# A change to a kernel

A Trainium2 kernel in raw Bass for eight cores. Each change is traced through the code before it is run; then its result is given, and at the end why.

## The inputs

From the reference program:

~~~python
kernel_name = 'mk_hybrid_d2_jaxref_r8_0025a0'
~~~

The reference program's inputs, by name, type and shape, before any split over the cores:

~~~text
L0_attn_a_x: float32 [4, 512, 128]
L0_attn_a_Wq: float32 [128, 128]
L0_attn_a_bq: float32 [128]
L0_attn_a_Wk: float32 [128, 128]
L0_attn_a_bk: float32 [128]
L0_attn_a_Wv: float32 [128, 128]
L0_attn_a_bv: float32 [128]
L0_attn_a_Wo: float32 [128, 128]
L0_attn_a_bo: float32 [128]
L0_attn_b_w_cq: float32 [128, 96]
L0_attn_b_g_qnorm: float32 [96]
L0_attn_b_w_dq_nope: float32 [96, 512]
L0_attn_b_w_dq_rope: float32 [96, 1024]
L0_attn_b_w_ckv: float32 [128, 32]
L0_attn_b_g_kvnorm: float32 [32]
L0_attn_b_w_dk_nope: float32 [32, 512]
L0_attn_b_w_dv: float32 [32, 512]
L0_attn_b_w_krope: float32 [128, 64]
L0_attn_b_w_imp: float32 [128, 1]
L0_attn_b_w_selk: float32 [128, 1536]
L0_attn_b_w_selv: float32 [128, 512]
L0_attn_b_w_wink: float32 [128, 1536]
L0_attn_b_w_winv: float32 [128, 512]
L0_attn_b_w_gate: float32 [128, 3]
L0_attn_b_w_proj: float32 [512, 128]
L0_ffn_n1_w: float32 [128]
L0_ffn_n2_w: float32 [128]
L0_ffn_wq: float32 [128, 128]
L0_ffn_wk: float32 [128, 128]
L0_ffn_wv: float32 [128, 128]
L0_ffn_wo: float32 [128, 128]
L0_ffn_qn_w: float32 [8]
L0_ffn_kn_w: float32 [8]
L0_ffn_gate_w: float32 [4, 128]
L0_ffn_e0_up: float32 [256, 128]
L0_ffn_e0_down: float32 [128, 256]
L0_ffn_e1_w1: float32 [256, 128]
L0_ffn_e1_w2: float32 [256, 128]
L0_ffn_e1_down: float32 [128, 256]
L0_ffn_e2_l1: float32 [256, 128]
L0_ffn_e2_l2: float32 [256, 256]
L0_ffn_e2_l3: float32 [256, 256]
L0_ffn_e2_l4: float32 [128, 256]
L0_ffn_e3_down: float32 [128, 128]
L0_ffn_e3_up: float32 [256, 128]
L0_ffn_e3_out: float32 [128, 256]
L1_attn_a_Wq: float32 [128, 128]
L1_attn_a_bq: float32 [128]
L1_attn_a_Wk: float32 [128, 128]
L1_attn_a_bk: float32 [128]
L1_attn_a_Wv: float32 [128, 128]
L1_attn_a_bv: float32 [128]
L1_attn_a_Wbeta: float32 [128, 128]
L1_attn_a_bbeta: float32 [128]
L1_attn_a_Walpha: float32 [128, 128]
L1_attn_a_balpha: float32 [128]
L1_attn_b_w_qkv: float32 [128, 3072]
L1_attn_b_w_gates: float32 [128, 16]
L1_attn_b_w_out: float32 [1024, 128]
L1_ffn_weight: float32 [128, 128]
L1_ffn_bias: float32 [128]
~~~

## The kernel

This version passes the check below. Parts that the changes do not touch are left out, as marked.

~~~python
from contextlib import ExitStack
import numpy as np
from concourse import mybir
F32 = mybir.dt.float32
BF16 = mybir.dt.bfloat16
ALU = mybir.AluOpType
ACT = mybir.ActivationFunctionType
AX = mybir.AxisListType
P = 128
BATCH, SEQ, D = 4, 512, 128
CORES = 8
NT = SEQ // P
# ... lines 13 to 37 left out
    at, out = 0, {}
    for name, rows, cols in table:
# ... lines 40 to 72 left out
def ln_scalar(act, m, s, tiles=NT):
# ... lines 74 to 82 left out
def linear_attention(nc, m, x, weights, tables):
# ... lines 84 to 87 left out
    with ExitStack() as ctx:
# ... lines 89 to 92 left out
        with nc.Block() as block:
# ... lines 94 to 104 left out
            def _(pe):
# ... lines 106 to 118 left out
                for t in range(NT):
                    pe.matmul(m.ps[1 + t][:, 0:384], m.YT[:, t * P:(t + 1) * P], m.w["a_wqkv"],
                              start=False, stop=True, skip_group_check=True).then_inc(s["proj"], 1)
                def turn(g):
                    for k, pad in enumerate((m.Kp, m.Qp)):
# ... lines 124 to 130 left out
                        mm.then_inc(s["turned"], 1)
                def scores(g):
                    pe.wait_ge(s["laid"], 2 * g + 2)
                    if g:
                        pe.wait_ge(s["masked"], 4 * g)
# ... lines 136 to 140 left out
                    mm.then_inc(s["scores"], 1)
# ... lines 142 to 151 left out
                def values(g):
# ... lines 153 to 159 left out
                    pe.wait_ge(s["masked"], 4 * g + 4)
# ... lines 161 to 165 left out
                    mm.then_inc(s["numden"], 1)
# ... lines 167 to 171 left out
                for g in range(NG):
# ... lines 173 to 177 left out
                    if g + 2 == NG:
                        pe.wait_ge(s["laid"], 2 * NG)
                        for t in range(NT):
                            pe.matmul(m.ps[7][:, t * P:(t + 1) * P], m.ones[0:1, 0:P],
                                      m.w["a_brow"][:, 384:512], start=(t == 0), stop=False,
                                      skip_group_check=True)
# ... lines 184 to 187 left out
            def _(act):
# ... lines 189 to 199 left out
                def lay(g):
                    act.wait_ge(s["turned"], 2 * g + 1)
                    act.copy(keys_of(g), m.ps[6][:]).then_inc(s["laid"], 1)
                    act.wait_ge(s["turned"], 2 * g + 2)
# ... lines 204 to 211 left out
            def _(dve):
# ... lines 213 to 235 left out
                def masks(g):
                    if g >= 2:
                        dve.wait_ge(s["numden"], g - 1)
# ... lines 239 to 243 left out
                    dve.wait_ge(s["scores"], g + 1)
                    for j in range(4):
                        dve.tensor_tensor(weights_of(g, j).rearrange("p (c i) -> p c i", c=NT),
                                          m.ps[j][:].rearrange("p (c i) -> p c i", c=NT),
                                          m.t["upto"].unsqueeze(1).to_broadcast([P, NT, P]),
                                          ALU.mult).then_inc(s["masked"], 1)
# ... lines 250 to 269 left out
                pool.tensor_copy(m.identb[:], m.t["ident"])
# ... lines 271 to 282 left out
def take_numden(act, m, s, g):
    act.wait_ge(s["numden"], g + 1)
    act.copy(m.Aall[:, g, :], m.ps[5][:]).then_inc(s["numden_out"], 1)
def invert(dve, m, s, g, eps=0.0):
    dve.wait_ge(s["numden_out"], g + 1)
    if g:
        dve.wait_ge(s["normed"], g)
    dve.transpose(m.R[:], m.Aall[:, g, :]).then_inc(s["den_turned"], 1)
    dve.wait_ge(s["den_turned"], g + 1)
    dens, small = m.R[:].rearrange("p (n r) -> p n r", r=32)[:, :, 8], m.g16b[:]
    if eps:
        dve.tensor_scalar(small, dens, eps, None, ALU.add).then_inc(s["den_eps"], 1)
        dve.wait_ge(s["den_eps"], g + 1)
        dens = small
    dve.reciprocal(small, dens).then_inc(s["rden"], 1)
def widen(engine, m, s, g):
    engine.wait_ge(s["rden"], g + 1)
    engine.tensor_copy(m.A[:].rearrange("p (n r) -> p n r", r=32), m.g16b[:].unsqueeze(2).to_broadcast([P, 16, 32])
                       ).then_inc(s["rden_wide"], 1)
def turn_back(dve, m, s, g):
    dve.wait_ge(s["rden_wide"], g + 1)
    dve.transpose(m.R[:], m.A[:]).then_inc(s["spread"], 1)
def scale_nums(engine, m, s, g):
    engine.wait_ge(s["spread"], g + 1)
    engine.tensor_tensor(m.Aall[:, g, :], m.Aall[:, g, :], m.R[:], ALU.mult).then_inc(s["normed"], 1)
# ... lines 308 to 314 left out
def project(pe, m, s, bank, weights, started=False):
    for g in range(NG):
        pe.wait_ge(s["normed"], g + 1)
# ... lines 318 to 326 left out
HEAD_COLS = 1280
def unit_cols(u):
    return sum(WIDTH[kt] for kt, _ in UNITS[u])
def score_max(pe, m, q, k, before, done, tiles=range(NT), places=range(NT), bank_of=lambda m, place: m.ps[place % 2]):
    for place in places:
        before(place)
        i = tiles[place]
        bank = bank_of(m, place)
        pe.matmul(bank[:, 0:(i + 1) * P], q[:, i * P:(i + 1) * P], k[:, 0:(i + 1) * P],
                  start=True, stop=False, skip_group_check=True)
        pe.matmul(bank[:, i * P:(i + 1) * P], m.identb[:], m.mask_qk[:], start=False, stop=True,
                  skip_group_check=True).then_inc(done, 1)
def score_unit(pe, m, q, k, u, bank, done):
    for n, (kt, at) in enumerate(UNITS[u]):
        pe.matmul(bank[:, at:at + WIDTH[kt]], k[:, kt * P:(kt + 1) * P], q[:, kt * P:SEQ],
                  start=(n == 0), stop=False, skip_group_check=True)
        mm = pe.matmul(bank[:, at:at + P], m.identb[:], m.mask_kq[:], start=False, stop=True,
                       skip_group_check=True)
# ... lines 345 to 347 left out
def rms_scalar_sum(act, m, s, after=None):
# ... lines 349 to 356 left out
def rms_vector(dve, m, s):
# ... lines 358 to 360 left out
    dve.reciprocal(m.rstd[:], m.std[:]).then_inc(s["sq_rstd"], 1)
# ... lines 362 to 365 left out
def rms_tensor(pe, m, s, bank):
    for t in range(NT):
        pe.wait_ge(s["h_ready"], t + 1)
        pe.transpose(m.ps[bank][:, t * P:(t + 1) * P], m.H[:, t, :], m.ident).then_inc(s["h_turned"], 1)
# ... lines 370 to 390 left out
TURNS = head_turns()
# ... lines 392 to 398 left out
def maxima_at(n):
    early = {-1: [0, 1, 2], 0: [3], 1: [4, 5]}
    return early[n] if n in early else [n + LOOK_AHEAD] if n + LOOK_AHEAD < 16 else []
def ffn_attention(nc, m):
# ... lines 403 to 410 left out
    probs = m.big[:].rearrange("p (n c) -> p n c", c=HEAD_COLS)
# ... lines 412 to 415 left out
    with ExitStack() as ctx:
# ... lines 417 to 420 left out
        with nc.Block() as block:
# ... lines 422 to 441 left out
            def _(pe):
# ... lines 443 to 448 left out
                def turn(i):
                    what, pair, _ = TURNS[i]
# ... lines 451 to 460 left out
                    mm.then_inc(s["turned"], 1)
# ... lines 462 to 475 left out
                def second(n, units):
                    wait_laid(pe, s, TURN_AT["max", n // 2])
                    for u in units:
                        if 3 * n + u >= 2:
                            pe.wait_ge(s["probs"], 3 * n + u - 1)
                        score_unit(pe, m, queries[:, n // 2, :], keys[:, n, :], u, m.ps[2 + (3 * n + u) % 2], s["scores"])
                def values(g, tiles):
                    if g:
                        pe.wait_ge(s["numden_out"], g)
                    for kt in tiles:
                        pe.wait_ge(s["probs"], 12 * g + 10 + [kt in [i for i, _ in unit] for unit in UNITS].index(True))
# ... lines 487 to 490 left out
                    if NT - 1 in tiles:
                        mm.then_inc(s["numden"], 1)
# ... lines 493 to 521 left out
            def _(act):
# ... lines 523 to 526 left out
                for half in range(2):
# ... lines 528 to 534 left out
                    act.wait_ge(s["head_mean"], half + 1)
                    act.activation(m.hstd[:, r], m.hmean[:, r], ACT.Sqrt).then_inc(s["head_std"], 1)
                warm(act, m, ACT.Exp)
                def lay(i):
                    what, pair, _ = TURNS[i]
                    act.wait_ge(s["turned"], i + 1)
# ... lines 541 to 569 left out
                for n in range(16):
                    for u in range(3):
                        act.wait_ge(s["scores"], 3 * n + u + 1)
                        act.activation(probs[:, n % 6, UNIT_AT[u]:UNIT_AT[u] + unit_cols(u)],
                                       m.ps[2 + (3 * n + u) % 2][:, 0:unit_cols(u)], ACT.Exp, scale=scale
                                       ).then_inc(s["probs"], 1)
# ... lines 576 to 585 left out
            def _(dve):
# ... lines 587 to 597 left out
                dve.reciprocal(roots, roots).then_inc(s["ln_rstd"], 1)
# ... lines 599 to 603 left out
                def head_sums(half):
# ... lines 605 to 609 left out
                    dve.wait_ge(s["head_sum"], 2 * half + 2)
                    dve.tensor_scalar(m.hmean[:, r], flat(m.hsum)[:, r], 0.125, FFN_EPS, ALU.mult, ALU.add
                                      ).then_inc(s["head_mean"], 1)
                def norm_heads(half):
                    r = slice(64 * half, 64 * half + 64)
                    dve.wait_ge(s["head_std"], half + 1)
                    dve.reciprocal(flat(m.hsum)[:, r], m.hstd[:, r]).then_inc(s["head_rstd"], 1)
                    dve.wait_ge(s["head_rstd"], half + 1)
                    for t in (2 * half, 2 * half + 1):
                        dve.wait_ge(s["vcopy"], t + 1)
                        dve.tensor_tensor(qk[:, :, t, :, :],
                                          m.ps[1 + t][:, 0:256].rearrange("p (n j d) -> p n j d", j=2, d=8),
                                          m.hsum[:, t, :].rearrange("p (n j) -> p n j", j=2).unsqueeze(3)
                                          .to_broadcast([P, 16, 2, 8]), ALU.mult).then_inc(s["normed_qk"], 1)
# ... lines 624 to 630 left out
                def split(n, part):
# ... lines 632 to 637 left out
                    dve.tensor_copy(hi_q, q.unsqueeze(2).to_broadcast([P, rows, 3, 8])).then_inc(s["hi_q"], 1)
# ... lines 639 to 667 left out
                for n in range(16):
# ... lines 669 to 672 left out
                    for i, (what, pair, after) in enumerate(TURNS):
                        if after == n and LAID[i] != "laid":
                            dve.wait_ge(s["turned"], i + 1)
# ... lines 676 to 707 left out
def experts(nc, m, quantize_weight):
    with ExitStack() as ctx:
        s, used = sems(nc, ctx, "moe", RMS_SEMS + "gate_sum logits gmax gshift gexp gsum grec probs gt "
                       "eq eqlow rank_terms rank kept topsum topeps toprec weights hidden_sum hidden gated out_sum "
                       "mixed residual chain weight_ready weight_turned weight_laid")
        with nc.Block() as block:
# ... lines 714 to 717 left out
            def _(pe):
# ... lines 719 to 723 left out
                for n, (name, sources, w, at, func) in enumerate(HIDDEN):
# ... lines 725 to 738 left out
                    while outs and outs[0][0] == n:
# ... lines 740 to 747 left out
                        for t in range(NT):
# ... lines 749 to 751 left out
                            mm = pe.matmul(m.ps[6 + done % 2][:, r], m.hid[:, TILE[b], r],
                                           m.w[w][:, P:256], start=False, stop=True,
                                           skip_group_check=True)
                        mm.then_inc(s["out_sum"], 1)
                        done += 1
                if quantize_weight:
                    pe.wait_ge(s["weight_ready"], 1)
                    pe.wait_ge(s["hidden"], len(HIDDEN))
                    pe.transpose(m.ps[0][:, 0:P], m.PT[:, 0, P:2 * P], m.ident).then_inc(s["weight_turned"], 1)
# ... lines 761 to 779 left out
            def _(dve):
# ... lines 781 to 794 left out
                dve.reciprocal(m.g4b[:], m.g4[:]).then_inc(s["grec"], 1)
                dve.wait_ge(s["grec"], 1)
                dve.tensor_tensor(te(m.g16), te(m.g16b), over(m.g4b[:]), ALU.mult
                                  ).then_inc(s["probs"], 1)
                dve.wait_ge(s["probs"], 1)
# ... lines 800 to 822 left out
                dve.reciprocal(m.g4b[:], m.g4[:]).then_inc(s["toprec"], 1)
# ... lines 824 to 888 left out
for at, item in enumerate(maxima(0)):
# ... lines 890 to 906 left out
def latent_attention(nc, m, mw):
    scale = 96 ** -0.5
    X = m.banks[:, 0:4, :]
    with ExitStack() as ctx:
# ... lines 911 to 950 left out
        with nc.Block() as block:
# ... lines 952 to 982 left out
            def _(pe):
# ... lines 984 to 986 left out
                def put(item):
# ... lines 988 to 1010 left out
                    elif kind == "before":
# ... lines 1012 to 1014 left out
                        for t in range(1, NT):
                            mm = pe.matmul(bank[:, t:4], m.ones[:], m.small[:, 20:24 - t], start=False, stop=True,
                                           skip_group_check=True)
# ... lines 1018 to 1028 left out
                    elif kind == "max":
# ... lines 1030 to 1039 left out
                        cols = (i + 1) * P
# ... lines 1041 to 1044 left out
                        mm = pe.matmul(tiles[:, :, i * P:cols], m.identb[:],
                                       m.mask_qk[:].unsqueeze(1).to_broadcast([P, len(heads), P]), start=False, stop=True,
                                       skip_group_check=True)
# ... lines 1048 to 1069 left out
                def scores(n, u, parts):
                    g, x = QUADS[n]
                    if 0 in parts:
                        if 3 * n + u:
                            pe.wait_ge(s["probs"], exps_count(n, u) - 2)
# ... lines 1075 to 1089 left out
                    if 3 in parts:
                        mm.then_inc(s["scores"], 1)
                def values(n, u, tiles, last):
# ... lines 1093 to 1097 left out
                    if n and u == 0:
                        pe.wait_ge(s["num_out"], n)
                        pe.wait_ge(s["den_out"], n)
                    v = m.V1 if x == LATENT else m.VW
                    for kt in tiles:
                        at = dict(UNITS[u])[kt]
                        for bank in (4, 5) if n == LAST else (4,):
                            for j in range(4):
                                mm = pe.matmul(m.ps[bank][32 * j:32 * j + 32, kt * P:SEQ],
                                               v[:, kt, 4 * g + j, :] if bank == 4 else m.ones[:, 0:32],
                                               m.probs[u][:, j, at:at + WIDTH[kt]], start=(kt == 0), stop=(kt == 2),
                                               skip_group_check=True)
                    if last:
                        mm.then_inc(s["read"], 1)
                def denominators(n):
                    pe.wait_ge(s["summed"], 3 * n + 3)
                    for j in range(4):
                        mm = pe.matmul(m.ps[5][32 * j:32 * j + 32, P:SEQ], m.ones[:, 0:32], m.den_sum[:, j, P:SEQ],
                                       start=True, stop=True, skip_group_check=True)
                    mm.then_inc(s["read"], 1)
# ... lines 1118 to 1122 left out
                def latents():
# ... lines 1124 to 1142 left out
                    mm.then_inc(s["turned"], 1)
# ... lines 1144 to 1184 left out
                pe.wait_ge(s["probs"], exps_count(n, 2))
                for g in range(NG):
                    pe.wait_ge(s["normed"], min(2 * g + 2, n))
# ... lines 1188 to 1193 left out
                for t in range(NT):
                    mm = pe.matmul(m.ps[0][:, t * P:(t + 1) * P], m.nums[n % 2][:, t * P:(t + 1) * P],
                                   m.w["m_proj"][:, 3 * P:4 * P], start=False, stop=True,
                                   skip_group_check=True)
                mm.then_inc(s["out_sum"], 1)
            @block.scalar
            def _(act):
# ... lines 1201 to 1253 left out
                def exponentials(n, u):
                    act.wait_ge(s["scores"], scores_count(n, u))
# ... lines 1256 to 1258 left out
                    cols = unit_cols(u)
                    for j in (0, 2):
                        act.activation(m.probs[u][:, j:j + 2, 0:cols], X[:, j:j + 2, 0:cols], ACT.Exp, scale=scale
                                       ).then_inc(s["probs"], 1)
                def take_num(n):
                    act.wait_ge(s["read"], 3 * n + 3)
                    if n >= 2:
                        act.wait_ge(s["normed"], n - 1)
                    act.copy(m.nums[n % 2], m.ps[4]).then_inc(s["num_out"], 1)
# ... lines 1268 to 1282 left out
                act.wait_ge(s["turned"], 1)
                act.activation(m.NCT, m.ps[7][:], ACT.Copy, scale=m.w["m_gqkv"]).then_inc(s["laid"], 1)
                warm(act, m, ACT.Exp)
                for item in OPENING:
                    if not by_vector(item):
                        if item == ("v1", 0):
                            act.wait_ge(s["gates"], 1)
# ... lines 1290 to 1322 left out
            def _(dve):
                def take(item):
                    kind, bank = item[0], ring(item)
                    wait_filled(dve, item)
                    if kind in ("q", "win"):
# ... lines 1328 to 1332 left out
                        done = dve.tensor_tensor(m.R2[part], bank, m.t["rope_s"], ALU.mult)
# ... lines 1334 to 1363 left out
                    elif kind == "vs":
                        done = dve.scalar_tensor_tensor(
# ... lines 1366 to 1384 left out
                def invert(n):
                    dve.wait_ge(s["read"], 3 * n + 3)
                    if n:
                        dve.wait_ge(s["spread"], n)
                    dve.transpose(m.turned, m.ps[5]).then_inc(s["den_out"], 1)
                    dve.wait_ge(s["den_out"], n + 1)
                    dens = m.turned.rearrange("p (n r) -> p n r", r=32)[:, :, 0]
                    dve.reciprocal(m.g16b[:], dens).then_inc(s["rden"], 1)
                def turn_back(n):
                    dve.wait_ge(s["rden"], n + 1)
                    dve.tensor_copy(m.turned.rearrange("p (n r) -> p n r", r=32),
                                    m.g16b[:].unsqueeze(2).to_broadcast([P, 16, 32])).then_inc(s["rden_wide"], 1)
                    dve.wait_ge(s["rden_wide"], n + 1)
                    if n >= 2:
                        dve.wait_ge(s["normed"], n - 1)
                    dve.transpose(m.dens[n % 2], m.turned).then_inc(s["spread"], 1)
                def scale_picked(g):
# ... lines 1402 to 1405 left out
                    dve.reciprocal(m.g64b[:, 0:16], sums).then_inc(s["picked_rden"], 1)
# ... lines 1407 to 1413 left out
                def squares():
                    dve.wait_ge(s["latent"], NT)
                    dve.tensor_copy(m.R[:, 0:2 * P], m.ps[3][:, 0:2 * P]).then_inc(s["copied"], 1)
# ... lines 1417 to 1428 left out
                def rope_key(half, to, table):
                    dve.wait_ge(s["krope"], half + 1)
                    dve.scalar_tensor_tensor(to, m.ps[(0, 4)[half]], 1.0 / 16, m.t[table], ALU.mult, ALU.mult
                                             ).then_inc(s["rope_parts"], 1)
                def norm_latents():
                    dve.wait_ge(s["roots"], 1)
                    dve.reciprocal(m.small[:, 56:64], m.small[:, 40:48]).then_inc(s["rroots"], 1)
# ... lines 1436 to 1440 left out
                def spread_key(half):
                    r = slice(32 * half, 32 * half + 32)
                    dve.wait_ge(s["k_ready"], half + 1)
# ... lines 1444 to 1456 left out
                def scale_gates():
# ... lines 1458 to 1460 left out
                    dve.tensor_scalar(m.gates[:], m.small[:, 52:55], m.small[:, 16:17], None, ALU.mult
                                      ).then_inc(s["gates"], 1)
# ... lines 1463 to 1539 left out
                dve.wait_ge(s["num_out"], n + 1)
                dve.wait_ge(s["spread"], n + 1)
                dve.tensor_tensor(m.nums[n % 2], m.nums[n % 2], m.dens[n % 2], ALU.mult).then_inc(s["last"], 1)
# ... lines 1543 to 1545 left out
            def _(pool):
# ... lines 1547 to 1553 left out
                def cut(n, u):
                    pool.wait_ge(s["probs"], exps_count(n, u))
# ... lines 1556 to 1559 left out
                def add(n, u):
                    pool.wait_ge(s["cut"], cuts_count(n, u))
                    for kt, at in UNITS[u]:
# ... lines 1563 to 1569 left out
                        else:
                            pool.wait_ge(s["summed"], 3 * n + (1, 0, 2, 1)[kt])
                        pool.tensor_tensor(to, before, m.probs[u][:, :, at:at + WIDTH[kt]], ALU.add).then_inc(s["summed"], 1)
                def norm(n):
                    g, x = QUADS[n]
                    num, den = m.nums[n % 2], m.dens[n % 2]
                    pool.wait_ge(s["spread"], n + 1)
                    pool.wait_ge(s["num_out"], n + 1)
                    if x == LATENT:
                        pool.tensor_tensor(m.Aall[:, g, :], num, den, ALU.mult).then_inc(s["normed"], 1)
                    else:
                        pool.tensor_tensor(num, num, den, ALU.mult).then_inc(s["part"], 1)
                        pool.wait_ge(s["part"], g + 1)
                        pool.tensor_tensor(m.Aall[:, g, :], m.Aall[:, g, :], num, ALU.add).then_inc(s["normed"], 1)
                def join(g):
                    pool.wait_ge(s["normed"], 2 * g + 1 if g else 2)
# ... lines 1586 to 1589 left out
                pool.tensor_tensor(m.KR[0], m.KR[0], m.Q[:, 4, :], ALU.subtract).then_inc(s["k_ready"], 1)
                pool.wait_ge(s["rope_parts"], 4)
                pool.tensor_tensor(m.KR[1], m.KR[1], m.Q[:, 3, :], ALU.add).then_inc(s["k_ready"], 1)
# ... lines 1593 to 1612 left out
def gated_attention(nc, m):
# ... lines 1614 to 1623 left out
    with ExitStack() as ctx:
# ... lines 1625 to 1627 left out
        with nc.Block() as block:
# ... lines 1629 to 1632 left out
            def _(pe):
# ... lines 1634 to 1642 left out
                for h in range(2):
# ... lines 1644 to 1647 left out
                    mm.then_inc(s["scores"], 1)
# ... lines 1649 to 1708 left out
            def _(dve):
# ... lines 1710 to 1772 left out
                for h in range(2):
                    dve.wait_ge(s["decay"], NT * (h + 1))
                    dve.wait_ge(s["scores"], h + 1)
# ... lines 1776 to 1790 left out
HALVES = 2
def quantize(dve, chain, done, src, dst, tmp, scales, columns, parts=1):
# ... lines 1793 to 1821 left out
def quantized_linear(nc, m, sw=None, out_row=None):
    x, tiles = (m.X, NT) if out_row is None else (m.XS, QT)
    cols, half = tiles * P, tiles * P // HALVES
    with ExitStack() as ctx:
        s, used = sems(nc, ctx, "fp6", LN_SEMS + "weights chain ready turned laid out_sum residual")
        with nc.Block() as block:
# ... lines 1828 to 1838 left out
            def _(dve):
                ln_vector(dve, m, s, x, tiles)
                dve.wait_ge(s["ln_y"], tiles)
                quantize(dve, s["chain"], s["ready"], flat(m.Y)[:, 0:cols], m.H.rearrange("p t d -> p (t d)")[:, 0:cols],
                         [m.PT[:, n, :] for n in range(4)], m.small, cols, HALVES)
                for h in range(HALVES):
                    dve.wait_ge(s["out_sum"], h + 1)
                    r = slice(h * half, (h + 1) * half)
                    dve.tensor_tensor(flat(x)[:, r], flat(x)[:, r], m.ps[1 + 2 * h][:, 0:half], ALU.add
                                      ).then_inc(s["residual"], 1)
            @block.tensor
            def _(pe):
                for h in range(HALVES):
                    for t in range(tiles // HALVES):
                        pe.matmul(m.ps[1 + 2 * h][:, t * P:(t + 1) * P], m.ones[0:1, 0:P], m.w["q_brow"],
                                  start=(t == 0), stop=False, skip_group_check=True)
                for h in range(HALVES):
                    pe.wait_ge(s["ready"], h + 1)
                    for t in range(tiles // HALVES):
                        mm = pe.transpose(m.ps[2 * h][:, t * P:(t + 1) * P], m.H[:, tiles // HALVES * h + t, :], m.ident)
                    mm.then_inc(s["turned"], 1)
                for h in range(HALVES):
                    pe.wait_ge(s["laid"], h + 1)
                    for t in range(tiles // HALVES):
                        mm = pe.matmul(m.ps[1 + 2 * h][:, t * P:(t + 1) * P], m.YT[:, h * half + t * P:h * half + (t + 1) * P],
                                       m.WQT[:], start=False, stop=True, skip_group_check=True)
                    mm.then_inc(s["out_sum"], 1)
            @block.scalar
            def _(act):
                ln_scalar(act, m, s, tiles)
                for h in range(HALVES):
                    act.wait_ge(s["turned"], h + 1)
                    act.copy(m.YT[:, h * half:(h + 1) * half], m.ps[2 * h][:, 0:half]).then_inc(s["laid"], 1)
        retire(m, ctx, used)
SOFTCAP = 50.0
QT = 2
OWN_TILES = [(0, 3), (1, 2)]
HEAD_P = 768
HP_AT = [0, 256, 512, 640]
HP_WIDTH = [256, 256, 128, 128]
CAP_UNITS = [[0, 1], [2, 3]]
CAP_BANKS = [[2, 3], [6, 7]]
PAIRS = 8
S_COLS = PAIRS * 3 * P + 4 * P + P
def own_rows_of(dve, pick, out, x, s, done):
    dve.tensor_scalar(out[:], x[:, 0:NT:3, :], pick[:, 0:1], None, ALU.mult).then_inc(s[done], 1)
    dve.wait_ge(s[done], 1)
    dve.scalar_tensor_tensor(out[:], x[:, 1:3, :], pick[:, 1:2], out[:], ALU.mult, ALU.add
                             ).then_inc(s[done], 1)
def capped_attention(nc, m):
    b = Named()
    b.w = m.hid[:, 0:6, :].rearrange("p n c -> p (n c)").rearrange("p (g c) -> p g c", g=PAIRS)
    b.q = [m.B1[:, n, :] for n in range(2)]
    b.k = [m.PT[:, n, :] for n in range(2)]
# ... lines 1893 to 1905 stand in the diff
            def _(sp):
                clear_stale(sp, m)
            @block.gpsimd
# ... lines 1909 to 1915 stand in the diff
                ln_tensor(pe, m, s, 2)
                pe.wait_ge(s["picks"], 2)
                pe.wait_ge(s["own_y"], 2)
                for t in range(QT):
                    mm = pe.transpose(m.ps[3][:, t * P:(t + 1) * P], m.YS[:, t, :], m.ident)
                mm.then_inc(s["own_turned"], 1)
                keep_warm(pe, m, m.ps[7], 2)
                def project_qk(g):
                    if g:
                        pe.wait_ge(s["v_laid"], g)
                    pe.matmul(m.ps[0][:, 0:256], b.w[:, g, 0:P], b.yst, start=True, stop=True)
                    if g:
                        pe.wait_ge(s["qk_laid"], 2 * g)
                    pe.matmul(m.ps[1][:], b.w[:, g, P:2 * P], m.YT[:], start=True, stop=True
# ... lines 1930 to 1936 left out
                def scores(g):
                    pe.wait_ge(s["qk_laid"], 2 * g + 2)
                    for u, tiles in enumerate(CAP_UNITS):
                        if g:
                            pe.wait_ge(s["tanhs"], 4 * g - 2 + 2 * u)
                        for kt in tiles:
                            at = HP_AT[kt] - HP_AT[tiles[0]]
                            for j in range(2):
                                r = slice(64 * j, 64 * j + 64)
                                mm = pe.matmul(m.ps[CAP_BANKS[u][j]][:, at:at + HP_WIDTH[kt]],
                                               b.k[g % 2][r, kt * P:(kt + 1) * P],
                                               b.q[g % 2][r, 256 - HP_WIDTH[kt]:256], start=True, stop=True)
                        mm.then_inc(s["scores"], 1)
                def values(g):
                    pe.wait_ge(s["masked"], 4 * g + 4)
                    pe.wait_ge(s["v_laid"], g + 1)
                    if g:
# ... lines 1954 to 1970 stand in the diff
                          ).then_inc(s["gate_sum"], 1)
                project_qk(0)
                project_v(0)
                pe.wait_ge(s["gates"], 1)
                scores(0)
                project_qk(1)
                project_v(1)
                for g in range(PAIRS):
                    if g + 1 < PAIRS:
                        scores(g + 1)
# ... lines 1981 to 1994 stand in the diff
                ln_scalar(act, m, s)
                ln_copy(act, m, s, 2)
                act.wait_ge(s["own_turned"], 1)
                act.copy(b.yst, m.ps[3][:, 0:256]).then_inc(s["own_yt"], 1)
# ... lines 1999 to 2019 stand in the diff
                take_num(PAIRS - 1)
            @block.vector
            def _(dve):
                ln_vector(dve, m, s)
                dve.wait_ge(s["ln_y"], NT)
                own_rows_of(dve, m.t["pick"], m.YS, m.Y, s, "own_y")
                own_rows_of(dve, m.t["pick"], m.XS, m.X, s, "own_x")
                def lay_qk(g):
                    dve.wait_ge(s["qk"], g + 1)
                    if g >= 2:
                        dve.wait_ge(s["scores"], 2 * g - 2)
                    dve.tensor_copy(b.q[g % 2], m.ps[0][:, 0:256]).then_inc(s["qk_laid"], 1)
                    dve.tensor_copy(b.k[g % 2], m.ps[1][:]).then_inc(s["qk_laid"], 1)
# ... lines 2033 to 2044 stand in the diff
                                      ).then_inc(s["masked"], 1)
                    last = p[:, HP_AT[3]:HP_AT[3] + P]
                    dve.tensor_tensor(last, last, mask[:, 3 * P:4 * P], ALU.mult).then_inc(s["masked"], 1)
                lay_qk(0)
# ... lines 2049 to 2080 stand in the diff
        retire(m, ctx, used)
def ffn(nc, m, quantize_weight=False):
    ffn_attention(nc, m)
    experts(nc, m, quantize_weight)
def batch_row(nc, m, out_row, x, weights, tables, m_weights, s_weights):
    linear_attention(nc, m, x, weights, tables)
    ffn(nc, m, quantize_weight=True)
    latent_attention(nc, m, m_weights)
    ffn(nc, m)
    gated_attention(nc, m)
    quantized_linear(nc, m, sw=s_weights)
    capped_attention(nc, m)
    quantized_linear(nc, m, out_row=out_row)
    m.stale.close()
def more_memory(sb, m, b12):
# ... lines 2096 to 2099 left out
    wide = sb("probs", [P, 3, 3, SEQ])
    m.probs_wide = wide
    cols = wide[:].rearrange("p h u c -> p (h u c)")
    m.S = cols[:, 0:768].rearrange("p (g c n) -> p g c n", g=2, c=3)
# ... lines 2104 to 2114 left out
    spread = m.Kp[:].rearrange("p t h d -> p (t h d)").bitcast(BF16).rearrange("p (j n) -> p j n", n=SEQ)
    m.KWB = sb("KWB", [P, 4, SEQ], BF16)
    m.stage, m.latent_stage = [spread[:, 0:3, :], spread[:, 3:6, :]], spread[:, 6, :]
    m.KR = [m.Q[:, 6, :], m.Q[:, 7, :]]
# ... lines 2119 to 2125 left out
    m.turned = big[:, spare + 512 * 6:spare + 512 * 7]
    m.probs = [cols[:, 0:2048].rearrange("p (j c) -> p j c", j=4), cols[:, 2048:4096].rearrange("p (j c) -> p j c", j=4),
# ... lines 2128 to 2130 left out
    m.nums, m.dens = ([own[:], big[:, spare + 512 * n:spare + 512 * n + 512]] for n, own in ((4, m.A), (5, m.R)))
# ... lines 2132 to 2134 left out
    m.small, m.own, m.gates = sb("small", [P, 64]), sb("own", [P, 20]), sb("gates", [P, 3])
    m.XS, m.YS = (m.hid[:, n, 0:QT * P].rearrange("p (t d) -> p t d", t=QT) for n in (8, 9))
    m.pick8 = m.hid[:, 10, 0:72]
    m.SELT = cols[:, 4096:4096 + P]
    m.den_sum = sb("den_sum", [P, 4, SEQ])
# ... lines 2140 to 2149 left out
        m.banks = ctx.enter_context(nc.psum_tensor("bank", [P, 8, 512], F32))
        m.ps = [m.banks[:, i, :] for i in range(8)]
# ... lines 2152 to 2155 left out
        m.ident = m.t["ident"]
# ... lines 2157 to 2163 left out
        m.Q = sb("Q", [P, 2 * NG, SEQ])
# ... lines 2165 to 2168 left out
        m.R, m.A = sb("R", [P, SEQ]), sb("A", [P, SEQ])
# ... lines 2170 to 2172 left out
def pack(table, parts):
    at, cols = offsets(table)
# ... lines 2175 to 2190 left out
def tables(place):
# ... lines 2192 to 2198 left out
    return pack(TABLES, {
        "ident": np.eye(P), "mask_qk": np.where(q > k, NEG, 0.0), "mask_kq": np.where(q < k, NEG, 0.0),
        "upto": k <= q, "before": k < q, "block": (k // 32) == (q // 32),
        "rope_c": np.tile(cos, (4, 1)), "rope_s": np.tile(sin, (4, 1)),
        "below": q < k,
        "iota": np.tile(np.arange(32), (P, 1)),
        "pick": np.tile(np.arange(2) == place, (P, 1)),
        "lower4": np.tile((e[None, :] < e[:, None]).reshape(1, 16), (P, 1)),
# ... lines 2207 to 2211 left out
def kernel(**inputs):
# ... lines 2213 to 2216 left out
    host = {name: np.ascontiguousarray(a) for name, a in host_arrays(**inputs).items()}
    x = host.pop("x")
    own = {name: host.pop(name) for name in ("tables", "s_weights")}
    cores = [dict(host, x=np.ascontiguousarray(x[c // 2]),
                  **{name: np.ascontiguousarray(a[c % 2]) for name, a in own.items()}) for c in range(CORES)]
    args = [nc.dram_tensor(name, cores[0][name].shape, F32, kind="ExternalInput").ap()
            for name in ("x", "weights", "tables", "m_weights", "s_weights")]
    args.append(nc.dram_tensor("out", (QT * P, D), F32, kind="ExternalOutput").ap())
    program(nc, *args)
    results = run_bass_kernel_spmd(nc, cores, core_ids=list(range(CORES))).results
    out = np.empty((BATCH, NT, P, D), np.float32)
    for c in range(CORES):
        out[c // 2, list(OWN_TILES[c % 2])] = results[c]["out"].reshape(QT, P, D)
    return out.reshape(BATCH, SEQ, D)
def host_arrays(**inputs):
    v = {n: np.asarray(a) for n, a in inputs.items()}
# ... lines 2233 to 2237 left out
    side = lambda *ws: np.concatenate(ws, axis=1)
    weights = pack(WEIGHTS, {
        "a_wqkv": side(a["Wq"].T, a["Wk"].T, a["Wv"].T), "a_wo": head_rows(a["Wo"].T),
        "a_brow": np.concatenate([a["bq"], a["bk"], a["bv"], a["bo"]]),
        "f_wqkv": side(f["wq"].T, f["wk"].T, f["wv"].T), "f_wo": head_rows(f["wo"].T),
        "f_n1": f["n1_w"], "f_n2": f["n2_w"], "f_qn": np.tile(f["qn_w"], (P, 1)), "f_kn": np.tile(f["kn_w"], (P, 1)),
# ... lines 2244 to 2248 left out
        "m_cq": b["w_cq"], "m_ckv": b["w_ckv"], "m_krope": np.concatenate([np.tile(half, (1, 4)) for half in np.split(b["w_krope"], 2, axis=1)], axis=1),
        "m_imp": np.tile(b["w_imp"], (1, P)), "m_gate": b["w_gate"], "m_gqkv": np.concatenate([b["g_qnorm"], b["g_kvnorm"]]),
        "m_dv": np.concatenate([np.zeros((96, 512), np.float32), b["w_dv"]]), "m_selv": b["w_selv"], "m_winv": b["w_winv"],
        "m_proj": b["w_proj"].reshape(NG, P, D).transpose(1, 0, 2),
        "g_wqk": side(g["Wq"].T, g["Wk"].T),
        "g_wkvab": side(g["Wk"].T, g["Wv"].T, g["Wbeta"].T, g["Walpha"].T),
        "g_bcol": np.stack([g["bq"], g["bk"]], axis=1),
        "g_brow": np.tile(np.concatenate([g["bk"], g["bv"], g["bbeta"], g["balpha"]]), (P, 1)),
        "s_wout": h["w_out"].reshape(8, P, D).transpose(1, 0, 2),
        "q_w": v["L1_ffn_weight"], "q_brow": v["L1_ffn_bias"],
    })
    m_weights = np.zeros((NG, P, M_COLS), np.float32)
    nope = np.concatenate([b["w_dq_rope"].reshape(96, 16, 64), b["w_dq_nope"].reshape(96, 16, 32)], axis=2)
    win, sel = rope_order(b["w_wink"], 16), rope_order(b["w_selk"], 16)
    for grp in range(NG):
        hs = slice(4 * grp, 4 * grp + 4)
        m_weights[grp, 96:P, 3 * 384:] = b["w_dk_nope"][:, 128 * grp:128 * grp + 128]
        for n, w in enumerate((nope, win, sel)):
# ... lines 2267 to 2273 stand in the diff
~~~

## The check

Each version is built for the chip and then run in the instruction-level simulator with its race detector on. The run must end, and the outputs must be finite and agree with the reference within bounds. A version can fail by a data race, a semaphore race, a deadlock, NaN or inf, wrong values, a read of memory that it has not written, or a refusal by the build. The simulator fills memory that was never written with NaN and refuses most reads of bytes that still belong to an earlier tile.

## Change 1, to the kernel above

~~~diff
--- before.py
+++ after.py
@@ -1893,13 +1893,21 @@
     b.v = [m.PT[:, 2 + n, :].rearrange("p (t c) -> p t c", t=NT) for n in range(2)]
     b.num = m.Q[:, 0:4, :].rearrange("p n c -> p (n c)").rearrange("p (g c) -> p g c", g=PAIRS)
     b.probs = m.probs_wide[:].rearrange("p h u c -> p (h u c)").rearrange("p (n c) -> p n c", c=HEAD_P)
-    b.gate, b.den, b.turned = (m.A[:, 0:256], m.A[:, 256:512], m.R[:, 0:256])
-    b.spread = [m.R[:, 256:512], m.Q[:, 4, 0:256]]
+    b.gate, b.den = m.A[:, 0:256], m.A[:, 256:512]
+    b.rden = [m.R[:, 0:256], m.R[:, 256:512]]
+    b.more = m.den_sum[:].rearrange("p j c -> p (j c)")[:, 0:2 * HEAD_P].rearrange("p (n c) -> p n c", c=HEAD_P)
     b.yst = m.Q[:, 5, 0:256]
     scale = 64 ** -0.5
+    def probs_of(g, j):
+        return b.probs[:, 2 * (g % 3) + j, :] if g % 3 < 2 else b.more[:, j, :]
+    def den_rows(g, j):
+        return 32 * (2 * j + g % 2)
+    def spread_of(g):
+        bank = ((1, 0), (3, 6))[g // 4][g % 4 // 2]
+        return m.ps[bank][:, 256 * (g % 2):256 * (g % 2) + 256]
     with ExitStack() as ctx:
         s, used = sems(nc, ctx, "cap", LN_SEMS + "picks own_x own_y own_turned own_yt gate_sum gates qk qk_laid v v_laid "
-                       "scores tanhs probs masked numden num_out den den_turned rden rden_back spread normed "
+                       "scores tanhs probs masked nums dens num_out den rden spread normed "
                        "out_sum residual")
         with nc.Block() as block:
             @block.sync
@@ -1909,7 +1917,7 @@
             def _(pool):
                 pool.memset(m.pick8, 0.0).then_inc(s["picks"], 1)
                 pool.wait_ge(s["picks"], 1)
-                pool.memset(m.pick8[:, 0:72:8], 1.0).then_inc(s["picks"], 1)
+                pool.memset(m.pick8[:, 0:72:2], 1.0).then_inc(s["picks"], 1)
             @block.tensor
             def _(pe):
                 keep_warm(pe, m, m.ps[7], 8)
@@ -1954,17 +1962,46 @@
                         pe.wait_ge(s["num_out"], g)
                     for kt in range(NT):
                         cols = slice(256 - HP_WIDTH[kt], 256)
-                        for j, what in ((0, "num"), (1, "den"), (1, "num"), (0, "den")):
-                            p = b.probs[:, 2 * (g % 2) + j, HP_AT[kt]:HP_AT[kt] + HP_WIDTH[kt]]
+                        for j in range(2):
                             r = slice(64 * j, 64 * j + 64)
-                            if what == "num":
-                                pe.matmul(m.ps[4][r, cols], b.v[g % 2][:, kt, r], p, start=(kt == 0),
-                                          stop=(kt == NT - 1), skip_group_check=True)
-                            else:
-                                mm = pe.matmul(m.ps[5][r, cols], m.pick8[:, (8 - g) % 8:(8 - g) % 8 + 64], p,
-                                               start=(kt == 0 and g == 0),
-                                               stop=(kt == NT - 1 and g == PAIRS - 1), skip_group_check=True)
-                    mm.then_inc(s["numden"], 1)
+                            mm = pe.matmul(m.ps[4][r, cols], b.v[g % 2][:, kt, r],
+                                           probs_of(g, j)[:, HP_AT[kt]:HP_AT[kt] + HP_WIDTH[kt]], start=(kt == 0),
+                                           stop=(kt == NT - 1), skip_group_check=True)
+                    mm.then_inc(s["nums"], 1)
+                def denominators(i):
+                    if i == 2:
+                        pe.wait_ge(s["den"], 1)
+                    for kt in range(NT):
+                        cols = slice(256 - HP_WIDTH[kt], 256)
+                        for g in (2 * i, 2 * i + 1):
+                            for j in range(2):
+                                at = den_rows(g, j)
+                                mm = pe.matmul(m.ps[5][at:at + 32, cols], m.pick8[:, i % 2:i % 2 + 32],
+                                               probs_of(g, j)[:, HP_AT[kt]:HP_AT[kt] + HP_WIDTH[kt]],
+                                               start=(kt == 0 and i % 2 == 0), stop=(kt == NT - 1 and i % 2 == 1),
+                                               skip_group_check=True)
+                    mm.then_inc(s["dens"], 1)
+                def spread(g):
+                    pe.wait_ge(s["rden"], g // 4 + 1)
+                    if g < 4:
+                        pe.wait_ge(s["v_laid"], PAIRS)
+                    else:
+                        pe.wait_ge(s["tanhs"], 4 * PAIRS)
+                    for j in range(2):
+                        at = den_rows(g, j)
+                        mm = pe.matmul(spread_of(g)[64 * j:64 * j + 64, :],
+                                       m.ident[at:at + 32, at + g // 2:at + g // 2 + 1].to_broadcast([32, 64]),
+                                       b.rden[g // 4][at:at + 32, :], start=True, stop=True, skip_group_check=True)
+                    mm.then_inc(s["spread"], 1)
+                def output(g):
+                    pe.wait_ge(s["normed"], g + 1)
+                    if g == 0:
+                        pe.wait_ge(s["tanhs"], 4 * PAIRS)
+                    for t in range(QT):
+                        mm = pe.matmul(m.ps[2][:, t * P:(t + 1) * P], b.num[:, g, t * P:(t + 1) * P],
+                                       m.w["s_wout"][:, g * P:(g + 1) * P], start=(g == 0 and t == 0),
+                                       stop=(g == PAIRS - 1), skip_group_check=True)
+                    return mm
                 pe.wait_ge(s["ln_yt"], 1)
                 pe.wait_ge(s["own_yt"], 1)
                 pe.matmul(m.ps[6][:, 0:256], m.hid[:, 7, 0:P], b.yst, start=True, stop=True
@@ -1981,14 +2018,19 @@
                     if g + 2 < PAIRS:
                         project_qk(g + 2)
                     values(g)
+                    if g % 2:
+                        denominators(g // 2)
                     if g + 2 < PAIRS:
                         project_v(g + 2)
-                for g in range(PAIRS):
-                    pe.wait_ge(s["normed"], g + 1)
-                    for t in range(QT):
-                        mm = pe.matmul(m.ps[2][:, t * P:(t + 1) * P], b.num[:, g, t * P:(t + 1) * P],
-                                       m.w["s_wout"][:, g * P:(g + 1) * P], start=(g == 0 and t == 0),
-                                       stop=(g == PAIRS - 1), skip_group_check=True)
+                    if g == PAIRS - 2:
+                        for early in range(4):
+                            spread(early)
+                for g in range(4):
+                    output(g)
+                for g in range(4, PAIRS):
+                    spread(g)
+                for g in range(4, PAIRS):
+                    mm = output(g)
                 mm.then_inc(s["out_sum"], 1)
             @block.scalar
             def _(act):
@@ -1999,21 +2041,22 @@
                 act.wait_ge(s["gate_sum"], 1)
                 act.activation(b.gate, m.ps[6][:, 0:256], ACT.Exp, scale=-1.0).then_inc(s["gates"], 1)
                 def take_num(g):
-                    act.wait_ge(s["numden"], g + 1)
+                    act.wait_ge(s["nums"], g + 1)
                     act.copy(b.num[:, g, :], m.ps[4][:, 0:256]).then_inc(s["num_out"], 1)
                 for g in range(PAIRS):
-                    if g >= 2:
-                        act.wait_ge(s["numden"], g - 1)
+                    if g >= 3:
+                        act.wait_ge(s["nums"], g - 2)
+                        act.wait_ge(s["dens"], (g - 3) // 2 + 1)
                     for u, tiles in enumerate(CAP_UNITS):
                         act.wait_ge(s["scores"], 2 * g + u + 1)
                         at, cols = HP_AT[tiles[0]], sum(HP_WIDTH[kt] for kt in tiles)
                         for j in range(2):
-                            act.activation(b.probs[:, 2 * (g % 2) + j, at:at + cols],
+                            act.activation(probs_of(g, j)[:, at:at + cols],
                                            m.ps[CAP_BANKS[u][j]][:, 0:cols], ACT.Tanh, scale=scale / SOFTCAP
                                            ).then_inc(s["tanhs"], 1)
                     for j in range(2):
                         act.wait_ge(s["tanhs"], 4 * g + 3 + j)
-                        p = b.probs[:, 2 * (g % 2) + j, :]
+                        p = probs_of(g, j)
                         act.activation(p, p, ACT.Exp, scale=SOFTCAP).then_inc(s["probs"], 1)
                     if g:
                         take_num(g - 1)
@@ -2033,12 +2076,12 @@
                 def lay_v(g):
                     dve.wait_ge(s["v"], g + 1)
                     if g >= 2:
-                        dve.wait_ge(s["numden"], g - 1)
+                        dve.wait_ge(s["nums"], g - 1)
                     dve.tensor_copy(b.v[g % 2].rearrange("p t c -> p (t c)"), m.ps[0][:]
                                     ).then_inc(s["v_laid"], 1)
                 def mask(n):
                     dve.wait_ge(s["probs"], n + 1)
-                    p = b.probs[:, 2 * (n // 2 % 2) + n % 2, :]
+                    p = probs_of(n // 2, n % 2)
                     three = p.rearrange("p (t c) -> p t c", c=256)[:, :, 0:P]
                     mask = m.hid[:, 6, :]
                     dve.tensor_tensor(three, three, mask[:, 0:3 * P].rearrange("p (t c) -> p t c", c=P), ALU.mult
@@ -2049,32 +2092,31 @@
                 lay_v(0)
                 lay_qk(1)
                 lay_v(1)
+                def invert_half(half):
+                    dve.wait_ge(s["dens"], 2 * half + 2)
+                    dve.wait_ge(s["gates"], 1)
+                    dve.scalar_tensor_tensor(b.den, b.gate, 1.0, m.ps[5][:, 0:256], ALU.add, ALU.mult
+                                             ).then_inc(s["den"], 1)
+                    dve.wait_ge(s["den"], half + 1)
+                    dve.reciprocal(b.rden[half], b.den).then_inc(s["rden"], 1)
+                    dve.wait_ge(s["rden"], half + 1)
+                def normalise(g):
+                    dve.wait_ge(s["spread"], g + 1)
+                    dve.wait_ge(s["num_out"], g + 1)
+                    dve.tensor_tensor(b.num[:, g, :], b.num[:, g, :], spread_of(g), ALU.mult).then_inc(s["normed"], 1)
                 for g in range(PAIRS):
                     mask(2 * g)
                     mask(2 * g + 1)
                     if g + 2 < PAIRS:
                         lay_qk(g + 2)
                         lay_v(g + 2)
-                dve.wait_ge(s["numden"], PAIRS)
-                dve.wait_ge(s["gates"], 1)
-                dve.scalar_tensor_tensor(b.den, b.gate, 1.0, m.ps[5][:, 0:256], ALU.add, ALU.mult
-                                         ).then_inc(s["den"], 1)
-                dve.wait_ge(s["den"], 1)
-                dve.transpose(b.turned, b.den).then_inc(s["den_turned"], 1)
-                dve.wait_ge(s["den_turned"], 1)
-                eight = b.turned.rearrange("p (n r) -> p n r", r=32)[:, :, 0:8]
-                dve.reciprocal(eight, eight).then_inc(s["rden"], 1)
-                dve.wait_ge(s["rden"], 1)
-                dve.transpose(b.den, b.turned).then_inc(s["rden_back"], 1)
-                dve.wait_ge(s["rden_back"], 1)
-                for g in range(PAIRS):
-                    if g >= 2:
-                        dve.wait_ge(s["normed"], g - 1)
-                    dve.stream_shuffle(b.spread[g % 2], b.den, [g] * 32).then_inc(s["spread"], 1)
-                    dve.wait_ge(s["spread"], g + 1)
-                    dve.wait_ge(s["num_out"], g + 1)
-                    dve.tensor_tensor(b.num[:, g, :], b.num[:, g, :], b.spread[g % 2], ALU.mult
-                                      ).then_inc(s["normed"], 1)
+                    if g == 4:
+                        invert_half(0)
+                for g in range(4):
+                    normalise(g)
+                invert_half(1)
+                for g in range(4, PAIRS):
+                    normalise(g)
                 dve.wait_ge(s["out_sum"], 1)
                 dve.wait_ge(s["own_x"], 2)
                 dve.tensor_tensor(flat(m.XS), flat(m.XS), m.ps[2][:, 0:256], ALU.add).then_inc(s["residual"], 1)
@@ -2267,7 +2309,7 @@
             parts = w[:, hs].reshape(w.shape[0], 4, 3, 32).transpose(0, 2, 1, 3)
             m_weights[grp, 0:w.shape[0], 384 * n:384 * n + 384] = parts.reshape(w.shape[0], 384)
     qkv = h["w_qkv"].reshape(P, 3, PAIRS, P).transpose(0, 2, 1, 3).reshape(P, PAIRS * 3 * P)
-    gate = np.tile(h["w_gates"].reshape(P, PAIRS, 2).transpose(0, 2, 1)[:, :, None, :], (1, 1, 8, 1)).reshape(P, P)
+    gate = np.tile(h["w_gates"].reshape(P, PAIRS // 2, 2, 2).transpose(0, 3, 2, 1)[:, :, :, None, :], (1, 1, 1, 8, 1)).reshape(P, P)
     s_weights = np.stack([np.concatenate([qkv, own_mask(place), gate], axis=1) for place in range(2)])
     return {"x": v["L0_attn_a_x"], "weights": weights, "tables": np.stack([tables(0), tables(1)]), "m_weights": m_weights,
             "s_weights": s_weights}
~~~

### Trace

1. Hunks in order:
 - Aliases: `b.rden` in `m.R`, `b.more` in `m.den_sum`, a third probs slot; `spread_of` in banks 1, 0, 3, 6; `den_rows`; semaphores `nums`, `dens` replace `numden`, and `den_turned`, `rden_back` go.
 - `pick8` ones every 2 columns instead of every 8.
 - PE: `values` writes bank 4 only; `denominators` writes bank 5; `spread` writes banks 1, 0, 3, 6; `output` writes bank 2.
 - PE main loop: denominators after odd g, early spreads at g == 6, then the tail.
 - ACT: waits and slots for three-deep probs.
 - DVE: `lay_v`, `mask`, `invert_half`, `normalise`.
 - Host: gate weight layout.

2. Is the row layout consistent? `pick8[:, i % 2:i % 2 + 32]` has ones at local columns 0, 2, .. for even i and 1, 3, .. for odd i. Row `at + c` of bank 5 thus takes pair g where c has the parity of g // 2. `spread` picks row `at + g // 2`: pair 5 (i = 2, half 1) with j = 0 uses row 32 + 2, even, as written. Gate columns become j*64 + (g%2)*32 + rep*8/2 + i, with i fastest over 4; row at + g//2 carries i = g//2. The values agree. The zeros in the one-hot meet only rows of bank 5 that both i of the half have filled, so no 0 times inf arises.

3. Accumulation flags in bank 5. `start=(kt == 0 and i % 2 == 0)` runs on four separate quadrants (0, 64, 32, 96), each covering all 256 columns at kt = 0. The Trainium skill's PSUM page says the clear is per bank × quadrant, so the four starts do not disturb each other. i = 1 then adds, its zeros landing on even rows. i = 2 starts again after `pe.wait_ge(s["den"], 1)`, which the DVE read of half 0 increments. Closed.

4. Can the three-slot probs be overwritten early? ACT at g = 3 (slot 0) waits nums >= 1, dens >= 1; denominators(0) covers pairs 0 and 1. At g = 5 (`b.more`, pair 2) it waits nums 3, dens 2; at g = 7 (slot 1, pair 4) nums 5, dens 3. denominators(2) covers pairs 4 and 5. Each reuse is gated. `b.more` is 1536 of 2048 columns of `den_sum`; tanh writes columns 0:256+256 and 512:768, so it is filled before exp and mask read it.

5. Deadlock? ACT g = 3 needs dens 1, issued by PE in trip 1 after values(1), which needs only mask of pair 1. DVE calls invert_half(0) in trip 4 after lay_v(6); dens 2 came in PE trip 3. denominators(2) in trip 5 needs den 1, and values(5) before it needs masks that DVE makes after invert_half(0). ACT g = 7 needs dens 3 from PE trip 5; scores(7) is issued at the start of trip 6. In the tail, output(0..3) needs normed 1..4, which DVE makes from the early spreads; invert_half(1) needs dens 4 from PE trip 7; spread(4..7) then needs rden 2. No cycle.

6. Are banks 1 and 0 free at the early spreads? PE has already passed `qk_laid` >= 16 in scores(7), and spread waits `v_laid` >= 8. Banks 3 and 6 wait for tanhs 32, their last readers. `b.den` is rewritten by invert_half(1) after `rden` >= 1 has been waited on. Ownership from earlier users is closed.

7. Two pairs share each spread bank. `spread_of(4)` is bank 3 columns 0:256, `spread_of(5)` bank 3 columns 256:512; 6 and 7 share bank 6. Each spread is a single matmul per half of the partitions with `start=True`; the later start clears bits, not data, so the values survive. But does anything order DVE's read of one half against PE's write of the other?

8. PE's tail runs `for g in range(4, PAIRS): spread(g)`. For g = 5 its waits are `rden` >= 2 and `tanhs` >= 32, both already met for g = 4. So spread(5) follows spread(4) at once. DVE's normalise(4) waits `spread` >= 5, which spread(4) gives, and `num_out` >= 5, long met, and then reads bank 3 columns 0:256 on all 128 partitions. spread(5) writes bank 3 columns 256:512 on partitions 0:64 and 64:128. No wait of PE names normed 5 before it; no wait of DVE names spread 6 before that read. The read and the write are unordered, in one bank and the same quadrants.

9. The columns are disjoint; does that close it? The PSUM page states that a TensorE write and a VectorE read on the same bank × quadrant collide even at disjoint columns, raise an error, and corrupt the read. Disjoint columns do not close it. Timing does not help either: DVE is idle on that very semaphore while PE has the next two matmuls ready. spread(7) against normalise(6) in bank 6 has the same form, though PE may have run ahead. normalise(0) against spread(1) in bank 1 is also unordered, but DVE still has masks of pair 7 to do, so the overlap in time is less likely there.

10. A second conflict within PE: spread(4) with j = 0 reads rows 0:32 and spread(5) with j = 0 rows 32:64, both writing partitions 0:64 of bank 3. The TensorE and PSUM pages say matmuls of different row tiles run concurrently and, in one tiling mode, must not write one bank × quadrant together. `scores` puts its two row halves in the separate banks `CAP_BANKS[u][j]`; `spread` does not separate pairs that way.

11. Legality of the rest: spread's K = 32 operands start at 0, 32, 64 or 96, both operands alike, and outputs at 0 or 64; the stationary is a step-0 view of 64 columns. normalise takes one PSUM input and writes SBUF. `output` in bank 2 waits tanhs 32. Nothing else fails here.

12. Weighing: values, counts and waits on data hold. The unordered bank sharing in steps 8 and 10 stands, and the first is met by the tail's natural timing. The forecast is a PSUM bank conflict reported as a race, most likely normalise(4) against spread(5) in bank 3; what remains open is whether the detector weighs banks or only bytes.

Verdict before the run: it fails with a data race (chance of passing: 27 in 100).

### Result

The version failed with a data race.

~~~text
PsumBankConflict: PSUM bank conflict (core 0): PE WRITE(bank) and the earlier PE WRITE(bank) both use PSUM bank 1, partitions 0-31, and nothing orders them: the earlier instruction is PE instruction #2733 and engine PE is only synchronized with PE instructions through #2716. PSUM collision: two Tensor Engine matmuls from different row tiles (stationary operands at SBUF partitions 0 and 32, tiling mode 32x64) write the same PSUM bank quadrant (partitions 0-63 and 0-63) without ordering. The PE array runs different row tiles of one tiling mode concurrently; on trn2 this is NRT error 1004 (PSUM_COLLISION) at 4 or more fp32 columns per matmul and silently wrong sums at 1-2 columns.
Prior Instruction I-7353 :  PE Matmult wait:S[cap_v_laid]>=8 out=[dt.float32@bank_set+512:[[4096, 64], [1, 256]]] in=[dt.float32@R_set:[[512, 32], [1, 256]], dt.float32@tables_sb_set:[[1970, 32], [0, 64]]] start_tensor_calc=True stop_tensor_calc=True tile_size=(32, 64) tile_position=(0, 0) 
Current Instruction I-7357 :  PE Matmult wait:S[cap_v_laid]>=8 out=[dt.float32@bank_set+768:[[4096, 64], [1, 256]]] in=[dt.float32@R_set+16384:[[512, 32], [1, 256]], dt.float32@tables_sb_set+63072:[[1970, 32], [0, 64]]] start_tensor_calc=True stop_tensor_calc=True tile_size=(32, 64) tile_position=(32, 0) 
~~~

## Trying a fix

Step 10 found it; the message shows it in spread(0) and spread(1), j = 0: row tiles 0 and 32, bank 1, partitions 0-63. Banks must hold pairs of equal parity, hence equal den_rows; step 8's reads additionally need normalise to wait for all four spreads of its half.

~~~diff
--- before.py
+++ after.py
@@ -1904,6 +1904,6 @@
         return 32 * (2 * j + g % 2)
     def spread_of(g):
-        bank = ((1, 0), (3, 6))[g // 4][g % 4 // 2]
-        return m.ps[bank][:, 256 * (g % 2):256 * (g % 2) + 256]
+        bank, at = ((1, 0), (3, 6))[g // 4][g % 2], 256 * (g % 4 // 2)
+        return m.ps[bank][:, at:at + 256]
     with ExitStack() as ctx:
         s, used = sems(nc, ctx, "cap", LN_SEMS + "picks own_x own_y own_turned own_yt gate_sum gates qk qk_laid v v_laid "
@@ -2102,5 +2102,5 @@
                     dve.wait_ge(s["rden"], half + 1)
                 def normalise(g):
-                    dve.wait_ge(s["spread"], g + 1)
+                    dve.wait_ge(s["spread"], 4 * (g // 4) + 4)
                     dve.wait_ge(s["num_out"], g + 1)
                     dve.tensor_tensor(b.num[:, g, :], b.num[:, g, :], spread_of(g), ALU.mult).then_inc(s["normed"], 1)
~~~

Pairs 0 and 2 now share bank 1 with the same row tile for each j, and likewise the other pairs, so queue order suffices. Waiting for 4 or 8 spreads keeps DVE reads behind every write to the two banks. No spread waits for a normed count of its own half, so no cycle arises. The remaining risk is a fault elsewhere in the tail that the first report hid. Chance of passing: 87 in 100.

The patched version passed the check.

The run confirms that equal-parity banks and the new waits together pass; the patched version was not run on a chip. The patch cures the fault and keeps the change. No run tested either hunk alone. The try says that banks "must hold pairs of equal parity", but a PE wait for the earlier row tile's completion would order the two writes as well. The cause's "all four spreads of its half" is more than step 8 needs: the bank of an even pair is complete after `spread(2)` or `spread(6)`, when the count is 3 or 7. That gives up the overlap of an even pair's `normalise` with the half's last spread.

## Why change 1 failed

The rule comes from the message and the PSUM and TensorE pages: matmuls of different row tiles of one tiling mode run concurrently and may not write one bank × quadrant together unless something orders them. Before the change these lines had no such matmuls: `stream_shuffle` spread the reciprocals into `b.spread`, in SBUF, so no PSUM bank was shared. A chip would be harmed: the message and the PSUM page give error 1004 at 4 or more columns, and these matmuls have 256.

The trace in hindsight. The forecast was right. Step 10 decided it: `scores` separates the row halves by bank and `spread` does not; it names bank 3, while the run met the same pattern first in bank 1. Step 12 ranked the other conflict first, "most likely normalise(4) against spread(5) in bank 3": the reported pair is two PE writes in bank 1. Step 5 is too narrow in saying that values(1) "needs only mask of pair 1": `values` also waits for `v_laid` >= 2 and `num_out` >= 1, but both are given before ACT reaches g = 3, so its finding of no cycle stands. The doubt whether the detector weighs banks is settled for two PE writes: it does, since their columns were disjoint. The DVE read conflict of steps 8 and 9 was never reported; the patched version orders it.

To carry over. When matmuls of one tiling mode with K below 128, such as 32 or 64, have operands at different start partitions and outputs in one PSUM bank, check that each pair of different row tiles writes different bank quadrants or has a wait or an explicit drain between; disjoint columns do not suffice.
